# Moving the attention mask conversion from the Pool engine to ScalarE, and regrouping the per-tile x and mask loads on the SP queue

A Trainium2 kernel in raw Bass, reviewed for correctness before it was run.

## The reference

~~~python
import numpy as np
import jax
import jax.numpy as jnp
def _softmax(x, axis=-1):
    return jax.nn.softmax(x, axis=axis)
def _gelu(x):
    return jax.nn.gelu(x, approximate=True)
def _silu(x):
    return jax.nn.silu(x)
def _sigmoid(x):
    return jax.nn.sigmoid(x)
def _layernorm(x, axis=-1, eps=1e-05):
    m = jnp.mean(x, axis=axis, keepdims=True)
    v = jnp.var(x, axis=axis, keepdims=True)
    return (x - m) / jnp.sqrt(v + eps)
def _scatter_add(tgt, idx, src, axis=0):
    return tgt.at[idx].add(src)
def _segment_sum(src, seg, n):
    return jax.ops.segment_sum(src, seg, n)
kernel_name = 'mk_xattn_ffn_d1_seqx_r2_cb70ed'
def setup_inputs(seed: int=0):
    np.random.seed(seed)
    _w = jnp.asarray
    def _rec_inputs():
        import jax
        import jax.numpy as jnp
        _rk = jax.random.key(seed)
        x = -0.0002928 + 1 * jax.random.normal(jax.random.fold_in(_rk, 1), (4, 2048, 512), jnp.float32)
        _lenS = 2048 - jax.random.randint(jax.random.fold_in(_rk, 7), (4,), 0, max(1, 2048 // 4) + 1, jnp.int32)
        _lenS2 = 77 - jax.random.randint(jax.random.fold_in(_rk, 8), (4,), 0, max(1, 77 // 4) + 1, jnp.int32)
        _ctx_1024P = jax.random.normal(jax.random.fold_in(_rk, 11), (4, 16, 512), jnp.float32)
        _ctx_1024c = jax.random.dirichlet(jax.random.fold_in(_rk, 511), 0.3 * jnp.ones((16,), jnp.float32), (4, 77))
        _ctx_1024t = jnp.einsum('bsk,bkd->bsd', _ctx_1024c, _ctx_1024P)
        _ctx_1024t = _ctx_1024t * jax.lax.rsqrt(jnp.mean(jnp.square(_ctx_1024t)) + 1e-12) * 0.953939
        ctx_1024 = -1.39393e-06 + 0.999914 * (_ctx_1024t + 0.3 * jax.random.normal(jax.random.fold_in(_rk, 611), (4, 77, 512), jnp.float32))
        _validS = jnp.arange(2048)[None, :] < _lenS[:, None]
        _validS2 = jnp.arange(77)[None, :] < _lenS2[:, None]
        _causal = jnp.tril(jnp.ones((2048, 2048), dtype=bool))
        mask_1x1xSxS2_bk0 = jnp.logical_not(jnp.broadcast_to(_validS2[0:1, None, None, :], (1, 1, 2048, 77)))
        return (x, ctx_1024, mask_1x1xSxS2_bk0)
    x, ctx_1024, mask_1x1xSxS2_bk0 = _rec_inputs()
    def _L0_xattn_setup():
        import jax, jax.numpy as jnp
        import numpy as np
        D_MODEL = 512
        NUM_HEADS = 16
        D_K = D_MODEL // NUM_HEADS
        B, L = (2, 1024)
        NEG = -1000000000.0
        def _split_heads(x):
            b, l, _ = x.shape
            return x.reshape(b, l, NUM_HEADS, D_K).transpose(0, 2, 1, 3)
        key = jax.random.key(seed)
        ks = jax.random.split(key, 11)
        s = 1.0 / np.sqrt(D_MODEL)
        inp = {'Q': jax.random.normal(ks[0], (B, L, D_MODEL), jnp.float32), 'K': jax.random.normal(ks[1], (B, L, D_MODEL), jnp.float32), 'V': jax.random.normal(ks[2], (B, L, D_MODEL), jnp.float32), 'mask': jnp.tril(jnp.ones((L, L), bool))[None, None], 'Wq': jax.random.normal(ks[3], (D_MODEL, D_MODEL), jnp.float32) * s, 'bq': jnp.zeros((D_MODEL,), jnp.float32), 'Wk': jax.random.normal(ks[4], (D_MODEL, D_MODEL), jnp.float32) * s, 'bk': jnp.zeros((D_MODEL,), jnp.float32), 'Wv': jax.random.normal(ks[5], (D_MODEL, D_MODEL), jnp.float32) * s, 'bv': jnp.zeros((D_MODEL,), jnp.float32), 'Wo': jax.random.normal(ks[6], (D_MODEL, D_MODEL), jnp.float32) * s, 'bo': jnp.zeros((D_MODEL,), jnp.float32)}
        return inp
    _L0_xattn_all = _L0_xattn_setup()
    _L0_xattn_in = {k: v for k, v in _L0_xattn_all.items() if k in ('Wq', 'bq', 'Wk', 'bk', 'Wv', 'bv', 'Wo', 'bo')}
    del _L0_xattn_all
    def _L0_ffn_setup():
        import jax, jax.numpy as jnp
        import numpy as np
        BLOCK = 16
        _GRID = jnp.array([0.0, 0.5, 1.0, 1.5, 2.0, 3.0, 4.0, 6.0], dtype=jnp.float32)
        _MID = jnp.array([0.25, 0.75, 1.25, 1.75, 2.5, 3.5, 5.0], dtype=jnp.float32)
        def fp4_quant_dequant(x):
            shape = x.shape
            xb = x.reshape(shape[:-1] + (shape[-1] // BLOCK, BLOCK))
            scale = jnp.max(jnp.abs(xb), axis=-1, keepdims=True) / 6.0
            scale = jnp.maximum(scale, jnp.float32(1e-12))
            xn = xb / scale
            idx = jnp.searchsorted(_MID, jnp.abs(xn))
            q = _GRID[idx] * jnp.sign(xn) * scale
            return q.reshape(shape)
        def fp4_linear(x, w):
            xq = fp4_quant_dequant(x)
            wq = fp4_quant_dequant(w)
            return jnp.einsum('bsk,nk->bsn', xq, wq)
        key = jax.random.key(seed)
        k1, k2, k3, k4 = jax.random.split(key, 4)
        H, I = (512, 1408)
        x = jax.random.normal(k1, (4, 2048, H), dtype=jnp.float32)
        w_gate = jax.random.normal(k2, (I, H), dtype=jnp.float32) * 0.02
        w_up = jax.random.normal(k3, (I, H), dtype=jnp.float32) * 0.02
        w_down = jax.random.normal(k4, (H, I), dtype=jnp.float32) * 0.02
        return {'x': x, 'w_gate': w_gate, 'w_up': w_up, 'w_down': w_down}
    _L0_ffn_all = _L0_ffn_setup()
    _L0_ffn_in = {k: v for k, v in _L0_ffn_all.items() if k in ('w_gate', 'w_up', 'w_down')}
    del _L0_ffn_all
    return {'x': x, 'ctx_1024': ctx_1024, 'mask_1x1xSxS2_bk0': mask_1x1xSxS2_bk0, 'L0_xattn_Wq': _L0_xattn_in['Wq'], 'L0_xattn_bq': _L0_xattn_in['bq'], 'L0_xattn_Wk': _L0_xattn_in['Wk'], 'L0_xattn_bk': _L0_xattn_in['bk'], 'L0_xattn_Wv': _L0_xattn_in['Wv'], 'L0_xattn_bv': _L0_xattn_in['bv'], 'L0_xattn_Wo': _L0_xattn_in['Wo'], 'L0_xattn_bo': _L0_xattn_in['bo'], 'L0_ffn_w_gate': _L0_ffn_in['w_gate'], 'L0_ffn_w_up': _L0_ffn_in['w_up'], 'L0_ffn_w_down': _L0_ffn_in['w_down']}
def reference(x, ctx_1024, mask_1x1xSxS2_bk0, L0_xattn_Wq, L0_xattn_bq, L0_xattn_Wk, L0_xattn_bk, L0_xattn_Wv, L0_xattn_bv, L0_xattn_Wo, L0_xattn_bo, L0_ffn_w_gate, L0_ffn_w_up, L0_ffn_w_down):
    import jax
    import jax.numpy as jnp
    def _L0_xattn_ref(Q, K, V, mask, Wq, bq, Wk, bk, Wv, bv, Wo, bo):
        import jax, jax.numpy as jnp
        import numpy as np
        D_MODEL = 512
        NUM_HEADS = 16
        D_K = D_MODEL // NUM_HEADS
        B, L = (2, 1024)
        NEG = -1000000000.0
        def _split_heads(x):
            b, l, _ = x.shape
            return x.reshape(b, l, NUM_HEADS, D_K).transpose(0, 2, 1, 3)
        q = _split_heads(Q @ Wq.T + bq)
        k = _split_heads(K @ Wk.T + bk)
        v = _split_heads(V @ Wv.T + bv)
        scores = jnp.einsum('bhqd,bhkd->bhqk', q, k) / jnp.sqrt(jnp.float32(D_K))
        scores = jnp.where(mask, scores, NEG)
        probs = jax.nn.softmax(scores, axis=-1)
        attn = jnp.einsum('bhqk,bhkd->bhqd', probs, v)
        b, h, l, dk = attn.shape
        o_in = attn.transpose(0, 2, 1, 3).reshape(b, l, D_MODEL)
        return o_in @ Wo.T + bo
    def _L0_ffn_ref(x, w_gate, w_up, w_down):
        import jax, jax.numpy as jnp
        import numpy as np
        BLOCK = 16
        _GRID = jnp.array([0.0, 0.5, 1.0, 1.5, 2.0, 3.0, 4.0, 6.0], dtype=jnp.float32)
        _MID = jnp.array([0.25, 0.75, 1.25, 1.75, 2.5, 3.5, 5.0], dtype=jnp.float32)
        def fp4_quant_dequant(x):
            shape = x.shape
            xb = x.reshape(shape[:-1] + (shape[-1] // BLOCK, BLOCK))
            scale = jnp.max(jnp.abs(xb), axis=-1, keepdims=True) / 6.0
            scale = jnp.maximum(scale, jnp.float32(1e-12))
            xn = xb / scale
            idx = jnp.searchsorted(_MID, jnp.abs(xn))
            q = _GRID[idx] * jnp.sign(xn) * scale
            return q.reshape(shape)
        def fp4_linear(x, w):
            xq = fp4_quant_dequant(x)
            wq = fp4_quant_dequant(w)
            return jnp.einsum('bsk,nk->bsn', xq, wq)
        gate = fp4_linear(x, w_gate)
        y = fp4_linear(x, w_up)
        h = jax.nn.silu(gate) * y
        return fp4_linear(h, w_down)
    x = x + _L0_xattn_ref(_layernorm(x, axis=-1), ctx_1024, ctx_1024, mask_1x1xSxS2_bk0, L0_xattn_Wq, L0_xattn_bq, L0_xattn_Wk, L0_xattn_bk, L0_xattn_Wv, L0_xattn_bv, L0_xattn_Wo, L0_xattn_bo)
    x = x + _L0_ffn_ref(_layernorm(x, axis=-1), L0_ffn_w_gate, L0_ffn_w_up, L0_ffn_w_down)
    return x
_drawn_inputs = setup_inputs
def setup_inputs(seed=0):
    import zlib
    import numpy as np
    out = dict(_drawn_inputs(seed))
    spreads = {'L0_xattn_bq': (0.0, 0.313),
     'L0_xattn_bk': (0.0, 0.8),
     'L0_xattn_bv': (0.0, 0.1),
     'L0_xattn_bo': (0.0, 0.1)}
    factors = {}
    for name, (base, spread) in spreads.items():
        noise = np.random.default_rng([zlib.crc32(name.encode()), seed]).standard_normal(out[name].shape)
        drawn = base * np.exp(spread * noise) if base else spread * noise
        out[name] = jnp.asarray(drawn.astype(out[name].dtype))
    for name, factor in factors.items():
        out[name] = (out[name] * factor).astype(out[name].dtype)
    return out
~~~

## The kernel before

This version passed the check below.

Parts that the change does not touch are left out, as marked.

~~~python
from contextlib import ExitStack
import concourse.bass as bass
from concourse import mybir
ALU = mybir.AluOpType
ACT = mybir.ActivationFunctionType
AX_X = mybir.AxisListType.X
F32 = mybir.dt.float32
BF16 = mybir.dt.bfloat16
U32 = mybir.dt.uint32
P = 128
BANK = 512
QUAD = 32
FP4_BLOCK = 16
LN_EPS = 1e-5
SCALE_FLOOR = 1e-12
MASKED = -float(2 ** 60)
EXPONENT_BITS = 0x7F800000
MAGIC = 1.5 * 2 ** 22
TIES_DOWN = 1.0 + 2.0 ** -22
def at_least(eng, sem, value):
    if not isinstance(value, int) or value > 0:
        eng.wait_ge(sem, value)
class Steps:
# ... lines 24 to 35 left out
    def restart(self):
        if self.count:
            self.eng.wait_ge(self.sem, self.count)
            self.eng.sem_clear(self.sem)
        self.count, self.last = 0, None
def xattn_fp4_ffn_kernel(nc, x, ctx, mask, wq, bq, wk, bk, wv, bv, wo, bo, w_gate, w_up, w_down, out):
    BATCH, SEQ, D = x.shape
    KEYS = ctx.shape[1]
    INNER = w_gate.shape[0]
    DK = 32
    HEADS = D // DK
    KC = D // P
    IC = INNER // P
    GH = P // DK
    GROUPS = HEADS // GH
    GW = GH * KEYS
    PC = 3
    PW = -(-GW // PC)
    P_OFF = [min(c * PW, GW - PW) for c in range(PC)]
    NPC = GROUPS * PC
    TILES = BATCH * SEQ // P
    TPB = SEQ // P
    CHUNKS = 4
    CW = INNER // CHUNKS
    HALF = INNER // 2
    SM_SCALE = float(DK) ** -0.5
    HI, LO = 0, 1
    PRODUCTS = [(HI, HI), (HI, LO), (LO, HI)]
    h_fills = [range(c, min(c + 4, IC)) for c in range(0, IC, 4)]
    x_t = x.rearrange("b (t p) d -> (b t) p d", p=P)
    out_t = out.rearrange("b (t p) d -> (b t) p d", p=P)
    mask_t = mask.rearrange("a b (t p) k -> (a b t) p k", p=P)
    k_scratch = nc.dram_tensor("k_scratch", [BATCH, P, 2 * GROUPS * GW], BF16, kind="Internal").ap()
    v_scratch = nc.dram_tensor("v_scratch", [BATCH, PW, 2 * PC * D], BF16, kind="Internal").ap()
    with ExitStack() as es:
        def sb(name, shape, dt=F32):
            return es.enter_context(nc.sbuf_tensor(name, shape, dt))
        def sem(name):
            return es.enter_context(nc.semaphore(name))
        bank = [es.enter_context(nc.psum_tensor(f"bank{n}", [P, BANK], F32)) for n in range(8)]
# ... lines 76 to 82 left out
        wdT = sb("wdT", [P, 2, IC, D], BF16)
        k_cur = sb("k_cur", [P, 2, GROUPS, GW], BF16)
        v_cur = sb("v_cur", [P, 2, PC, D], BF16)
        ident = sb("ident", [P, P])
        ident_b = sb("ident_b", [P, P], BF16)
        ones_b = sb("ones_b", [3 * QUAD, P], BF16)
        bq3 = sb("bq3", [3 * QUAD, D], BF16)
        bk_col = sb("bk_col", [P, GROUPS])
        bv_col = sb("bv_col", [P, KC])
        bv_rep = sb("bv_rep", [P, 2, KC, P], BF16)
# ... lines 93 to 95 left out
        xnT = sb("xnT", [P, 2, KC, P], BF16)
        qT = sb("qT", [P, 2, GROUPS, P], BF16)
        mask_raw = sb("mask_raw", [P, KEYS], mask.dtype)
        mask_b = sb("mask_b", [P, KEYS], BF16)
        neg_max = sb("neg_max", [P, HEADS])
        exp_bias = sb("exp_bias", [P, HEADS])
# ... lines 102 to 125 left out
        spare = wguT[:].rearrange("p a b c d -> p (a b c d)")
        k_room, c_room, v_room = BATCH * 2 * GROUPS * GW, 2 * KC * BATCH * 2 * KEYS, 2 * PC * D
        k_all = spare[:, 0:k_room].rearrange("p (b s g h k) -> p b s g h k", b=BATCH, s=2, g=GROUPS, h=GH)
        ctxT = spare[:, k_room:k_room + c_room].rearrange(
            "p (s c b r k) -> p s c b r k", s=2, c=KC, b=BATCH, r=2)
        v_st = [spare[:, k_room + c_room + n * v_room:k_room + c_room + (n + 1) * v_room].rearrange(
            "p (s c d) -> p s c d", s=2, c=PC) for n in range(2)]
# ... lines 133 to 138 left out
        v_masked = [x1_new[0:PW, :], x1_cur[0:PW, :]]
        assert (h_room.shape[1] >= 3 * KC * D + D + D // 2 and BATCH == 4
                and k_room + c_room + 2 * v_room <= 4 * KC * INNER)
        (wk_loaded, ctx_loaded, wv_loaded, wq_loaded, wo_loaded, bias_loaded, bo_loaded, w_loaded,
         kv_stored, kv_loaded, x_loaded, mask_loaded, out_stored) = (sem(n) for n in (
             "wk_loaded ctx_loaded wv_loaded wq_loaded wo_loaded bias_loaded bo_loaded w_loaded "
             "kv_stored kv_loaded x_loaded mask_loaded out_stored").split())
        (consts_done, biases_done, prep_ps, prep_hi, prep_lo, v_mul_done,
         w_exp, w_magic, w_read, w_quant, w_ps, w_hi, w_lo) = (sem(n) for n in (
             "consts_done biases_done prep_ps prep_hi prep_lo v_mul_done "
             "w_exp w_magic w_read w_quant w_ps w_hi w_lo").split())
        (mask_ready, xb_ready, ln1_stats, ln1_rstd, xn_ready, xnT_ps, xnT_hi, xnT_lo, q_ps, qT_hi, qT_lo,
         s_ps, s_max, exp_done, p_ready, pT_ps, pT_hi, pT_lo, oT_ps, oT_hi, oT_lo, o_ps, x1_done, x1_kept,
         ln2_stats, ln2_rstd, xn2_ready, xq_exp, xq_magic, xq_ready, xqT_ps, xqT_hi, xqT_lo) = (
             sem(n) for n in (
                 "mask_ready xb_ready ln1_stats ln1_rstd xn_ready xnT_ps xnT_hi xnT_lo q_ps qT_hi qT_lo "
                 "s_ps s_max exp_done p_ready pT_ps pT_hi pT_lo oT_ps oT_hi oT_lo o_ps x1_done x1_kept "
                 "ln2_stats ln2_rstd xn2_ready xq_exp xq_magic xq_ready xqT_ps xqT_hi xqT_lo").split())
        (gu_ps, tanh_done, h_done, hq_exp, hq_magic, hq_ready, hT_ps, hT_hi, hT_lo, down_done, out_ready,
         dve_step, pool_step) = (sem(n) for n in (
             "gu_ps tanh_done h_done hq_exp hq_magic hq_ready hT_ps hT_hi hT_lo down_done out_ready "
             "dve_step pool_step").split())
        fills = ([("weight", (0, wkT, kc)) for kc in range(KC)] + [("ctx", kc) for kc in range(KC)]
                 + [("weight", (1, wvT, kc)) for kc in range(KC)] + [("keys", g) for g in range(GROUPS)]
                 + [("values", (b, c)) for b in range(BATCH) for c in range(PC)]
                 + [("weight", (2, wqT, kc)) for kc in range(KC)]
                 + [("weight", (3, woT, kc)) for kc in range(KC)] + [("bias", None)])
        first_values = next(n for n, (kind, _) in enumerate(fills) if kind == "values")
        raw_sems = [wk_loaded, wv_loaded, wq_loaded, wo_loaded]
        def tiles(eng, step):
            step(None, None, 0)
            step(None, 0, 1)
            step(0, 1, 2)
            with eng.Fori(1, TILES - 2) as i:
                step(i, i + 1, i + 2)
            step(TILES - 2, TILES - 1, None)
            step(TILES - 1, None, None)
        block = es.enter_context(nc.Block())
        @block.sync
        def _(sp):
            sp.dma_start(attn_raw[0], wk.rearrange("(n p) k -> p n k", p=P)).then_inc(wk_loaded, 16)
            sp.dma_start(ctx_raw, ctx.rearrange("b k d -> k b d")).then_inc(ctx_loaded, 16)
            sp.dma_start(attn_raw[1], wv.rearrange("(n p) k -> p n k", p=P)).then_inc(wv_loaded, 16)
            sp.dma_start(bk_col[:], bk.rearrange("(g p) -> p g", p=P), allow_slow_non_contiguous=True).then_inc(bias_loaded, 16)
            sp.dma_start(bv_col[:], bv.rearrange("(g p) -> p g", p=P), allow_slow_non_contiguous=True).then_inc(bias_loaded, 16)
            for part in range(3):
                sp.dma_start(b_rows[QUAD * part:QUAD * part + 1, :],
                             bq.rearrange("(a d) -> a d", a=1)).then_inc(bias_loaded, 16)
            sp.dma_start(attn_raw[2], wq.rearrange("(n p) k -> p n k", p=P)).then_inc(wq_loaded, 16)
            sp.dma_start(attn_raw[3], wo.rearrange("(n p) k -> p n k", p=P)).then_inc(wo_loaded, 16)
            sp.dma_start(bo_all[:], bo.rearrange("(a d) -> a d", a=1).to_broadcast([P, D])).then_inc(bo_loaded, 16)
            sp.wait_ge(prep_lo, first_values)
            for b in range(BATCH):
                sp.dma_start(k_scratch[b], k_all[:, b].rearrange("p s g h k -> p (s g h k)")).then_inc(kv_stored, 16)
            for b in range(BATCH):
                sp.wait_ge(prep_lo, first_values + PC * (b + 1))
                sp.dma_start(v_scratch[b], v_st[b % 2][0:PW].rearrange("p s c d -> p (s c d)")).then_inc(kv_stored, 16)
            sp.wait_ge(kv_stored, 16 * 2 * BATCH)
            sp.dma_start(k_cur[:].rearrange("p s g w -> p (s g w)"), k_scratch[0]).then_inc(kv_loaded, 16)
            sp.dma_start(v_cur[0:PW].rearrange("p s c d -> p (s c d)"), v_scratch[0]).then_inc(kv_loaded, 16)
            def gate_up_rows(i):
                at_least(sp, w_read, 2 * i)
                sp.dma_start(raw[:, 0:D], w_gate[bass.ds(i * P, P), :]).then_inc(w_loaded, 16)
                sp.dma_start(raw[:, D:2 * D], w_up[bass.ds(i * P, P), :]).then_inc(w_loaded, 16)
            def down_rows(i):
                sp.wait_ge(w_read, 2 * i + 2 * IC)
                sp.dma_start(raw[:], w_down[bass.ds(i * P, P), :]).then_inc(w_loaded, 16)
            gate_up_rows(0)
            with sp.Fori(1, IC) as i:
                gate_up_rows(i)
            with sp.Fori(0, KC) as i:
                down_rows(i)
            def tile_rows(t):
                sp.wait_ge(xn_ready, t)
                sp.wait_ge(xb_ready, t)
                sp.dma_start(x_in, x_t[bass.ds(t, 1)].rearrange("a p d -> (a p) d")).then_inc(x_loaded, 16)
            def mask_rows(t, pos):
                sp.wait_ge(mask_ready, t)
                sp.dma_start(mask_raw[:], mask_t[bass.ds(pos, 1)].rearrange("a p k -> (a p) k")).then_inc(mask_loaded, 16)
            sp.wait_ge(prep_lo, len(fills))
            sp.dma_start(x_in, x_t[0]).then_inc(x_loaded, 16)
            sp.wait_ge(kv_loaded, 32)
            sp.dma_start(mask_raw[:], mask_t[0]).then_inc(mask_loaded, 16)
            with sp.Fori(0, BATCH - 1) as b:
                with sp.Fori(1, TPB) as j:
                    tile_rows(b * TPB + j)
                    mask_rows(b * TPB + j, j)
                tile_rows(b * TPB + TPB)
                sp.wait_ge(oT_ps, b * TPB + TPB)
                sp.dma_start(k_cur[:].rearrange("p s g w -> p (s g w)"),
                             k_scratch[bass.ds(b + 1, 1)].rearrange("a p w -> (a p) w")).then_inc(kv_loaded, 16)
                sp.dma_start(v_cur[0:PW].rearrange("p s c d -> p (s c d)"),
                             v_scratch[bass.ds(b + 1, 1)].rearrange("a p w -> (a p) w")).then_inc(kv_loaded, 16)
                sp.wait_ge(kv_loaded, b * 32 + 64)
                mask_rows(b * TPB + TPB, 0)
            with sp.Fori(1, TPB) as j:
                tile_rows(j + (BATCH - 1) * TPB)
                mask_rows(j + (BATCH - 1) * TPB, j)
        @block.gpsimd
        def _(pool):
            own = Steps(pool, pool_step)
            own.did(pool.memset(ident[:], 0.0))
            own.did(pool.memset(spare[:, 0:k_room].bitcast(U32), 0))
            own.did(pool.memset(bq3[:], 0.0))
            own.did(pool.memset(ones_b[:], 1.0))
            own.did(pool.memset(minus_half[:], -0.5))
            own.did(pool.memset(eps[:], LN_EPS))
            own.did(pool.memset(block_mask, 1.0))
            own.after()
            own.did(pool.affine_select(out=ident[:], in_=ident[:], compare_op=ALU.not_equal, fill=1.0, base=0,
                                       pattern=[[-1, P]], channel_multiplier=1))
            for c in range(PC):
                m = block_mask[:, c, :].rearrange("p (h d) -> p h d", h=GH)
                own.after()
                own.did(pool.affine_select(out=m, in_=m, compare_op=ALU.is_ge, fill=0.0, base=P_OFF[c],
                                           pattern=[[-KEYS, GH], [0, DK]], channel_multiplier=1))
                own.after()
                own.did(pool.affine_select(out=m, in_=m, compare_op=ALU.is_ge, fill=0.0, base=KEYS - 1 - P_OFF[c],
                                           pattern=[[KEYS, GH], [0, DK]], channel_multiplier=-1))
                if c and P_OFF[c] < c * PW:
                    own.after()
                    own.did(pool.affine_select(out=m, in_=m, compare_op=ALU.is_ge, fill=0.0,
                                               base=P_OFF[c] - c * PW, pattern=[[0, GH], [0, DK]],
                                               channel_multiplier=1))
            own.after()
            own.did(pool.tensor_copy(ident_b[:], ident[:]), consts_done, 1)
            own.restart()
            def rsqrt(n, done, value):
                _, mean_var, var_eps, rstd, shift = ln[n]
                own.did(pool.tensor_tensor(var_eps[:], mean_var[:, 1:2], eps[:], ALU.add))
                own.after()
                own.did(pool.tensor_tensor(rstd[:], var_eps[:], minus_half[:], ALU.pow))
                own.after()
                own.did(pool.tensor_scalar(shift[:], mean_var[:, 0:1], rstd[:, 0:1], -1.0, ALU.mult, ALU.mult),
                        done, value)
            def step(f, a, n):
                if n is not None:
                    pool.wait_ge(ln1_stats, n + 1)
                    rsqrt(0, ln1_rstd, n + 1)
                    pool.wait_ge(mask_loaded, n * 16 + 16)
                    at_least(pool, s_ps, n * GROUPS)
                    pool.wait_ge(pool_step, own.count)
                    own.did(pool.tensor_scalar(mask_b[:], mask_raw[:], 1.0, -MASKED, ALU.subtract, ALU.mult),
                            mask_ready, n + 1)
                if a is not None:
                    pool.wait_ge(ln2_stats, a + 1)
                    rsqrt(1, ln2_rstd, a + 1)
                if n is not None:
                    if a is None:
                        pool.wait_ge(prep_lo, len(fills))
                    at_least(pool, x1_done, n)
                    own.did(pool.tensor_tensor(xb, x_in, bo_all[:], ALU.add), xb_ready, n + 1)
                own.restart()
            tiles(pool, step)
        @block.tensor
        def _(pe):
            pe.wait_ge(consts_done, 1)
            waited = set()
            def split_product(dst, left, right, first=True, last=True):
                for n, (i, j) in enumerate(PRODUCTS):
                    ins = pe.matmul(dst, left(i), right(j), start=first and n == 0,
                                    stop=last and n == len(PRODUCTS) - 1)
                return ins
            for n, (kind, what) in enumerate(fills):
                ps = bank[n % 8]
                at_least(pe, prep_lo, n - 7)
                if kind == "weight":
                    which, _, kc = what
                    if which not in waited:
                        waited.add(which)
                        pe.wait_ge(raw_sems[which], 16)
                    for r in range(KC):
                        ins = pe.transpose(ps[:, r * P:(r + 1) * P],
                                           attn_raw[which][:, r, kc * P:(kc + 1) * P], ident[:])
                elif kind == "ctx":
                    if what == 0:
                        pe.wait_ge(ctx_loaded, 16)
                    for b in range(BATCH):
                        ins = pe.transpose(ps[:, b * KEYS:(b + 1) * KEYS],
                                           ctx_raw[:, b, what * P:(what + 1) * P], ident[0:KEYS, 0:KEYS])
                elif kind == "keys":
                    if what == 0:
                        pe.wait_ge(prep_lo, 2 * KC)
                    for kc in range(KC):
                        ins = split_product(ps[:, 0:BATCH * KEYS],
                                            lambda s: wkT[:, s, kc, what * P:(what + 1) * P],
                                            lambda s: ctxT[:, s, kc, :, 0, :], kc == 0, kc == KC - 1)
                elif kind == "values":
                    b, c = what
# ... lines 328 to 342 left out
            def gate_up(i):
                for half in range(2):
                    pe.wait_ge(w_quant, 2 * i + half + 1)
                    at_least(pe, w_lo, 2 * i + half - 1)
                    for kc in range(KC):
                        ins = pe.transpose(bank[half][:, kc * P:(kc + 1) * P],
# ... lines 349 to 363 left out
            def step(f, a, n):
                def gate_up_chunk(c):
                    at_least(pe, h_done, f * CHUNKS + (c - 1))
                    cols = slice(c * CW, (c + 1) * CW)
                    for kc in range(KC):
# ... lines 369 to 386 left out
                if a is not None:
                    pe.wait_ge(qT_lo, a + 1)
                    pe.wait_ge(mask_ready, a + 1)
                    for g in range(GROUPS):
                        ps = ring[g % 3][:, 0:GW]
                        if g == 3:
                            pe.wait_ge(exp_done, a * GROUPS + 1)
                        split_product(ps, lambda s: qT[:, s, g, :], lambda s: k_cur[:, s, g, :], last=False)
                        pe.matmul(ps.rearrange("p (h k) -> p h k", h=GH), ident_b[:],
                                  mask_b[:].unsqueeze(1).to_broadcast([P, GH, KEYS]),
                                  start=False, stop=True).then_inc(s_ps, 1)
                if f is not None:
                    gate_up_chunk(1)
# ... lines 400 to 412 left out
                if a is not None:
                    pe.wait_ge(pT_lo, a * 3 + 3)
                    for g in range(GROUPS):
                        for c in range(PC):
                            ins = split_product(ring[1][:, g * P:(g + 1) * P],
# ... lines 418 to 429 left out
                if f is not None:
                    at_least(pe, out_ready, f)
                    down_part(0)
                    pe.wait_ge(hq_ready, f * 2 + 2)
# ... lines 434 to 437 left out
                if n is not None:
                    pe.wait_ge(xn_ready, n + 1)
                    at_least(pe, x1_done, n)
                    for kc in range(KC):
                        ins = pe.transpose(ring[0][:, kc * P:(kc + 1) * P], xn[:, kc * P:(kc + 1) * P], ident[:])
                    ins.then_inc(xnT_ps, 1)
                    pe.wait_ge(xnT_lo, n + 1)
                    for g in range(GROUPS):
                        dst = ring[1][:, g * P:(g + 1) * P]
                        for kc in range(KC):
# ... lines 448 to 458 left out
        def _(act):
            for n, (kind, what) in enumerate(fills):
# ... lines 461 to 466 left out
                elif kind == "ctx":
                    act.copy(ctxT[:, HI, what], ps[:, 0:BATCH * KEYS].rearrange("p (b k) -> p b k", b=BATCH)
                             .unsqueeze(2).to_broadcast([P, BATCH, 2, KEYS])).then_inc(prep_hi, 1)
                elif kind == "keys":
                    if what == 0:
                        act.wait_ge(bias_loaded, 16 * 5)
                    for h in range(GH):
                        q = slice(h * QUAD, (h + 1) * QUAD)
                        ins = act.activation(k_all[q, :, HI, what, h, :],
                                             ps[q, 0:BATCH * KEYS].rearrange("p (b k) -> p b k", b=BATCH),
                                             ACT.Identity, bias=bk_col[q, what:what + 1])
                    ins.then_inc(prep_hi, 1)
                elif kind == "values":
                    b, c = what
                    if b >= 2 and c == 0:
                        act.wait_ge(kv_stored, 16 * (BATCH + b - 1))
                    act.wait_ge(v_mul_done, b * PC + c + 1)
                    act.copy(v_st[b % 2][0:PW, HI, c, :], v_masked[(b * PC + c) % 2]).then_inc(prep_hi, 1)
                else:
                    pass
            def magic(dst, ready, ready_at, done):
                act.wait_ge(ready, ready_at)
                act.activation(dst, dst, ACT.Relu, bias=-MAGIC, scale=MAGIC).then_inc(done, 1)
            def gate_up(i):
                for half in range(2):
                    magic(hm[:, half * D:(half + 1) * D], w_exp, 2 * i + half + 1, w_magic)
                for half in range(2):
                    act.wait_ge(w_ps, 2 * i + half + 1)
                    act.copy(wguT[:, half, HI, :, bass.ds(i * P, P)],
                             bank[half][:].rearrange("p (k n) -> p k n", k=KC)).then_inc(w_hi, 1)
            def down(i):
                for half in range(2):
                    magic(hm[:, half * HALF:(half + 1) * HALF], w_exp, 2 * i + 2 * IC + half + 1, w_magic)
                for n, ks in enumerate(h_fills):
                    act.wait_ge(w_ps, 3 * i + 2 * IC + n + 1)
                    act.copy(wdT[:, HI, ks.start:ks.stop, bass.ds(i * P, P)],
                             bank[2 + n][:, 0:len(ks) * P].rearrange("p (k n) -> p k n", k=len(ks))).then_inc(w_hi, 1)
            act.wait_ge(kv_stored, 16 * 2 * BATCH)
            gate_up(0)
            with act.Fori(1, IC) as i:
                gate_up(i)
            with act.Fori(0, KC) as i:
                down(i)
            def step(f, a, n):
                def tanh_chunk(c):
                    act.wait_ge(gu_ps, f * CHUNKS + (c + 1))
                    act.activation(tanh_g[:, c % 2, :], gate_ps[c % 2][:, 0:CW], ACT.Tanh, scale=0.5)\
                       .then_inc(tanh_done, 1)
                def h_high(m, slot):
                    act.wait_ge(hT_ps, f * 3 + (m + 1))
                    ks = h_fills[m]
                    act.copy(hT[:, HI, ks.start:ks.stop, :],
                             ring[slot][:, 0:len(ks) * P].rearrange("p (k n) -> p k n", k=len(ks))).then_inc(hT_hi, 1)
                if f is not None:
                    tanh_chunk(0)
                    if not isinstance(f, int) or f > 0:
                        act.wait_ge(out_ready, f)
                        act.dma_start(out_t[bass.ds(f - 1, 1)].rearrange("a p d -> (a p) d"), out_sb)\
                           .then_inc(out_stored, 16)
                if a is not None:
                    for g in range(GROUPS):
                        act.wait_ge(s_max, a * GROUPS + (g + 1))
                        for h in range(g * GH, (g + 1) * GH):
                            c = (h - g * GH) * KEYS
                            ins = act.activation(probs[:, h, :], ring[g % 3][:, c:c + KEYS], ACT.Exp,
                                                 bias=exp_bias[:, h:h + 1], scale=SM_SCALE,
                                                 accum_out=exp_sum[:, h:h + 1])
                        ins.then_inc(exp_done, 1)
                if f is not None:
                    tanh_chunk(1)
                if n is not None:
                    act.wait_ge(ln1_rstd, n + 1)
                    act.activation(xn, x_in, ACT.Identity, bias=ln[0][4][:, 0:1], scale=ln[0][3][:, 0:1])\
                       .then_inc(xn_ready, 1)
                if f is not None:
                    tanh_chunk(2)
                    magic(hm[:, 0:HALF], hq_exp, f * 2 + 1, hq_magic)
                if a is not None:
                    for m in range(NPC // 4):
                        act.wait_ge(pT_ps, a * 3 + (m + 1))
                        act.copy(pT[0:PW, HI, 4 * m:4 * m + 4, :],
                                 ring[(m + 1) % 3][0:PW, :].rearrange("p (c t) -> p c t", c=4)).then_inc(pT_hi, 1)
                if f is not None:
                    tanh_chunk(3)
                if a is not None:
                    act.wait_ge(oT_ps, a + 1)
                    act.copy(oT[:, HI], ring[1][:].rearrange("p (k t) -> p k t", k=KC)).then_inc(oT_hi, 1)
                if f is not None:
                    h_high(0, 2)
                    magic(hm[:, HALF:INNER], hq_exp, f * 2 + 2, hq_magic)
                if a is not None:
                    act.wait_ge(ln2_rstd, a + 1)
                    act.activation(xn2, x1_new[:], ACT.Identity, bias=ln[1][4][:, 0:1], scale=ln[1][3][:, 0:1])\
                       .then_inc(xn2_ready, 1)
                if f is not None:
                    h_high(1, 1)
                    h_high(2, 2)
                if a is not None:
                    magic(xm, xq_exp, a + 1, xq_magic)
                if n is not None:
                    act.wait_ge(xnT_ps, n + 1)
                    act.copy(xnT[:, HI], ring[0][:].rearrange("p (k t) -> p k t", k=KC)).then_inc(xnT_hi, 1)
                    act.wait_ge(q_ps, n + 1)
                    act.copy(qT[:, HI], ring[1][:].rearrange("p (k t) -> p k t", k=KC)).then_inc(qT_hi, 1)
                if a is not None:
                    act.wait_ge(xqT_ps, a + 1)
                    act.copy(xqT[:, HI], ring[2][:].rearrange("p (k t) -> p k t", k=KC)).then_inc(xqT_hi, 1)
                    at_least(act, out_ready, a)
                    act.copy(x1_cur[:], x1_new[:]).then_inc(x1_kept, 1)
            tiles(act, step)
            act.wait_ge(out_ready, TILES)
            act.dma_start(out_t[TILES - 1], out_sb).then_inc(out_stored, 16)
            act.wait_ge(out_stored, 16 * TILES)
        @block.vector
        def _(dve):
            own = Steps(dve, dve_step)
            def low(dst, ps, high, signal, value):
                return own.did(dve.tensor_tensor(dst, ps, high, ALU.subtract), signal, value)
            dve.wait_ge(bias_loaded, 16 * 5)
            dve.wait_ge(consts_done, 1)
            for part in range(3):
                row = slice(QUAD * part, QUAD * part + 1)
                for _ in range(part):
                    own.did(dve.tensor_copy(b_part[row, :], b_rows[row, :]))
                    own.after()
                    own.did(dve.tensor_tensor(b_rows[row, :], b_rows[row, :], b_part[row, :], ALU.subtract))
                    own.after()
                own.did(dve.tensor_copy(bq3[row, :], b_rows[row, :]))
# ... lines 595 to 601 left out
            for n, (kind, what) in enumerate(fills):
                ps = bank[n % 8]
                if kind not in ("values", "bias"):
                    dve.wait_ge(prep_hi, n + 1)
                if kind == "weight":
                    _, dst, kc = what
                    low(dst[:, LO, kc, :], ps[:], dst[:, HI, kc, :], prep_lo, n + 1)
                elif kind == "ctx":
                    low(ctxT[:, LO, what], ps[:, 0:BATCH * KEYS].rearrange("p (b k) -> p b k", b=BATCH)
                        .unsqueeze(2).to_broadcast([P, BATCH, 2, KEYS]), ctxT[:, HI, what], prep_lo, n + 1)
                elif kind == "keys":
                    for h in range(GH):
                        q = slice(h * QUAD, (h + 1) * QUAD)
                        last = own.did(dve.scalar_tensor_tensor(
                            k_all[q, :, LO, what, h, :], ps[q, 0:BATCH * KEYS].rearrange("p (b k) -> p b k", b=BATCH),
                            bk_col[q, what:what + 1], k_all[q, :, HI, what, h, :], ALU.add, ALU.subtract),
                            *((prep_lo, n + 1) if h == GH - 1 else ()))
                elif kind == "values":
# ... lines 620 to 624 left out
                    if b >= 2 and c == 0:
                        dve.wait_ge(kv_stored, 16 * (BATCH + b - 1))
                    own.did(dve.tensor_tensor(
                        v_masked[v % 2].rearrange("p (g d) -> p g d", g=GROUPS),
                        ps[0:PW, :].rearrange("p (g d) -> p g d", g=GROUPS),
                        block_mask[:, c, :].unsqueeze(1).to_broadcast([PW, GROUPS, P]), ALU.mult), v_mul_done, v + 1)
                    if v:
                        values_low(*divmod(v - 1, PC))
                    if v == BATCH * PC - 1:
                        values_low(b, c)
                else:
# ... lines 636 to 641 left out
            def scales(src, sc, gain):
# ... lines 643 to 646 left out
                up = own.did(dve.tensor_scalar(sc[:, 1, 0:nb], sc[:, 0, 0:nb], TIES_DOWN / 6.0, gain * SCALE_FLOOR,
                                               ALU.mult, ALU.max))
                own.did(dve.tensor_scalar(sc[:, 2, 0:nb], sc[:, 0, 0:nb], -1.0 / (6.0 * gain), -SCALE_FLOOR,
                                          ALU.mult, ALU.min))
                own.after(up)
                return own.did(dve.reciprocal(sc[:, 3, 0:nb], sc[:, 1, 0:nb]))
            def spread(sc, row, nb):
                return sc[:, row, 0:nb].unsqueeze(2).to_broadcast([P, nb, FP4_BLOCK])
            def normalise(src, sc, val, mag, after, exp_sem, exp_at, *read):
                nb = src.shape[-1] // FP4_BLOCK
                own.after(after)
                v = own.did(dve.tensor_tensor(blocks(val), blocks(src), spread(sc, 3, nb), ALU.mult), *read)
                own.after(v)
                own.did(dve.tensor_scalar(mag.bitcast(U32), val.bitcast(U32), EXPONENT_BITS, None,
                                          ALU.bitwise_and), exp_sem, exp_at)
            def round_to_grid(jobs, magic_sem, done, at):
# ... lines 663 to 666 left out
                for n, (val, mag, tot, res, sc) in enumerate(jobs):
                    own.after(marks[n])
                    marks[n] = own.did(dve.scalar_tensor_tensor(tot, mag, MAGIC, tot, ALU.add, ALU.subtract))
                for n, (val, mag, tot, res, sc) in enumerate(jobs):
                    nb = val.shape[-1] // FP4_BLOCK
                    own.after(marks[n])
                    own.did(dve.tensor_tensor(blocks(res), blocks(tot), spread(sc, 2, nb), ALU.mult), done, at(n))
            def half_jobs(width):
                return [tuple(t[:, s * width:(s + 1) * width] for t in (hv, hm, hs, hq)) + (h_sc[:, s],)
# ... lines 676 to 686 left out
            def gate_up_low(i):
                for half in range(2):
                    dve.wait_ge(w_hi, 2 * i + half + 1)
                    cols = bass.ds(i * P, P)
                    low(wguT[:, half, LO, :, cols], bank[half][:].rearrange("p (k n) -> p k n", k=KC),
                        wguT[:, half, HI, :, cols], w_lo, 2 * i + half + 1)
            def down_low(i):
                for n, ks in enumerate(h_fills):
                    dve.wait_ge(w_hi, 3 * i + 2 * IC + n + 1)
                    cols = bass.ds(i * P, P)
                    low(wdT[:, LO, ks.start:ks.stop, cols],
                        bank[2 + n][:, 0:len(ks) * P].rearrange("p (k n) -> p k n", k=len(ks)),
# ... lines 699 to 711 left out
            def step(f, a, n):
                halves = half_jobs(HALF)
                def h_chunk(c):
                    dve.wait_ge(tanh_done, f * CHUNKS + (c + 1))
                    m = own.did(dve.scalar_tensor_tensor(silu2[:, c % 2, :], tanh_g[:, c % 2, :], 1.0,
                                                         gate_ps[c % 2][:, 0:CW], ALU.add, ALU.mult))
                    own.after(m)
                    return own.did(dve.tensor_tensor(h2[:, c * CW:(c + 1) * CW], silu2[:, c % 2, :],
                                                     up_ps[c % 2][:, 0:CW], ALU.mult), h_done, f * CHUNKS + (c + 1))
                def h_normalise(s, ready):
                    own.after(ready)
# ... lines 723 to 739 left out
                if a is not None:
                    for g in range(GROUPS):
                        dve.wait_ge(s_ps, a * GROUPS + (g + 1))
                        hs_g = slice(g * GH, (g + 1) * GH)
                        m = own.did(dve.tensor_reduce(neg_max[:, hs_g],
# ... lines 745 to 752 left out
                if a is not None:
                    dve.wait_ge(exp_done, a * GROUPS + GROUPS)
                    own.did(dve.reciprocal(inv_sum[:], exp_sum[:]))
                    own.after()
# ... lines 757 to 807 left out
_INS = ['x', 'ctx_1024', 'mask_1x1xSxS2_bk0', 'L0_xattn_Wq', 'L0_xattn_bq', 'L0_xattn_Wk', 'L0_xattn_bk',
        'L0_xattn_Wv', 'L0_xattn_bv', 'L0_xattn_Wo', 'L0_xattn_bo', 'L0_ffn_w_gate', 'L0_ffn_w_up', 'L0_ffn_w_down']
_OUTS = [((4, 2048, 512), 'float32')]
def kernel(**inputs):
# ... lines 812 to 817 left out
    for name in _INS:
# ... lines 819 to 822 left out
        args.append(nc.dram_tensor(f"in_{name}_dram", a.shape, _mybir.dt.from_np(a.dtype), kind="ExternalInput").ap())
    for i, (shape, dtype) in enumerate(_OUTS):
        dt = _mybir.dt.from_np(_np.dtype(dtype))
        args.append(nc.dram_tensor(f"out_{i}_dram", shape, dt, kind="ExternalOutput").ap())
# ... lines 827 to 831 left out
~~~

## The change

The change takes the mask-to-bias conversion off Pool, so that Pool's per-tile work is only the two rsqrt chains and the `xb` add. ScalarE now produces `mask_b` with one `Identity` activation, `2^60 * mask - 2^60`, placed right after the LN1 normalise. On SP the waits of a tile are gathered in front, so that the `x_in` and `mask_raw` DMAs are issued back to back. At a batch change the mask load still follows the reload of `k_cur` and `v_cur`, so `mask_ready` still tells PE that the new keys are in place.

~~~diff
--- before.py
+++ after.py
@@ -207,34 +207,39 @@
             with sp.Fori(1, IC) as i:
                 gate_up_rows(i)
             with sp.Fori(0, KC) as i:
                 down_rows(i)
-            def tile_rows(t):
+            def tile_waits(t):
                 sp.wait_ge(xn_ready, t)
                 sp.wait_ge(xb_ready, t)
+            def tile_rows(t):
                 sp.dma_start(x_in, x_t[bass.ds(t, 1)].rearrange("a p d -> (a p) d")).then_inc(x_loaded, 16)
-            def mask_rows(t, pos):
+            def mask_rows(pos):
+                sp.dma_start(mask_raw[:], mask_t[bass.ds(pos, 1)].rearrange("a p k -> (a p) k")).then_inc(mask_loaded, 16)
+            def tile_and_mask(t, pos):
+                tile_waits(t)
                 sp.wait_ge(mask_ready, t)
-                sp.dma_start(mask_raw[:], mask_t[bass.ds(pos, 1)].rearrange("a p k -> (a p) k")).then_inc(mask_loaded, 16)
+                tile_rows(t)
+                mask_rows(pos)
             sp.wait_ge(prep_lo, len(fills))
             sp.dma_start(x_in, x_t[0]).then_inc(x_loaded, 16)
             sp.wait_ge(kv_loaded, 32)
             sp.dma_start(mask_raw[:], mask_t[0]).then_inc(mask_loaded, 16)
             with sp.Fori(0, BATCH - 1) as b:
                 with sp.Fori(1, TPB) as j:
-                    tile_rows(b * TPB + j)
-                    mask_rows(b * TPB + j, j)
+                    tile_and_mask(b * TPB + j, j)
+                tile_waits(b * TPB + TPB)
                 tile_rows(b * TPB + TPB)
                 sp.wait_ge(oT_ps, b * TPB + TPB)
                 sp.dma_start(k_cur[:].rearrange("p s g w -> p (s g w)"),
                              k_scratch[bass.ds(b + 1, 1)].rearrange("a p w -> (a p) w")).then_inc(kv_loaded, 16)
                 sp.dma_start(v_cur[0:PW].rearrange("p s c d -> p (s c d)"),
                              v_scratch[bass.ds(b + 1, 1)].rearrange("a p w -> (a p) w")).then_inc(kv_loaded, 16)
                 sp.wait_ge(kv_loaded, b * 32 + 64)
-                mask_rows(b * TPB + TPB, 0)
+                sp.wait_ge(mask_ready, b * TPB + TPB)
+                sp.dma_start(mask_raw[:], mask_t[0]).then_inc(mask_loaded, 16)
             with sp.Fori(1, TPB) as j:
-                tile_rows(j + (BATCH - 1) * TPB)
-                mask_rows(j + (BATCH - 1) * TPB, j)
+                tile_and_mask(j + (BATCH - 1) * TPB, j)
         @block.gpsimd
         def _(pool):
             own = Steps(pool, pool_step)
             own.did(pool.memset(ident[:], 0.0))
@@ -274,13 +279,8 @@
             def step(f, a, n):
                 if n is not None:
                     pool.wait_ge(ln1_stats, n + 1)
                     rsqrt(0, ln1_rstd, n + 1)
-                    pool.wait_ge(mask_loaded, n * 16 + 16)
-                    at_least(pool, s_ps, n * GROUPS)
-                    pool.wait_ge(pool_step, own.count)
-                    own.did(pool.tensor_scalar(mask_b[:], mask_raw[:], 1.0, -MASKED, ALU.subtract, ALU.mult),
-                            mask_ready, n + 1)
                 if a is not None:
                     pool.wait_ge(ln2_stats, a + 1)
                     rsqrt(1, ln2_rstd, a + 1)
                 if n is not None:
@@ -537,8 +537,12 @@
                 if n is not None:
                     act.wait_ge(ln1_rstd, n + 1)
                     act.activation(xn, x_in, ACT.Identity, bias=ln[0][4][:, 0:1], scale=ln[0][3][:, 0:1])\
                        .then_inc(xn_ready, 1)
+                    act.wait_ge(mask_loaded, n * 16 + 16)
+                    at_least(act, s_ps, n * GROUPS)
+                    act.activation(mask_b[:], mask_raw[:], ACT.Identity, bias=MASKED, scale=-MASKED)\
+                       .then_inc(mask_ready, 1)
                 if f is not None:
                     tanh_chunk(2)
                     magic(hm[:, 0:HALF], hq_exp, f * 2 + 1, hq_magic)
                 if a is not None:
~~~

## The check

The check is the build for the chip, then a run in the instruction-level simulator with its race detector on. The run must end, and the outputs must be finite and agree with the reference within bounds. The ways it can end:

A. it passes
B. a data race: two accesses to the same memory (SBUF, PSUM or DRAM) that nothing orders, a PSUM bank conflict among them
C. a semaphore race: a wait that different increments can meet, or an increment or clear that is not ordered with a wait and can change what the wait sees
D. deadlock or hang: instructions wait on each other for ever, whether the build finds the cycle, the simulator stops, or the run times out
E. NaN or inf turns up in an output or on the way
F. wrong values: finite, but they differ from the reference by more than the check allows
G. a read of memory that was never written or still holds another tile's data, or an access out of bounds
H. the build refuses the kernel: no space, an operand or instruction that the hardware rules do not allow, or a check of the builder such as low-precision accumulation
I. the chip stops the program with an error

## The review, before the run

**Greatest risk: the new wait in ScalarE's queue at a batch change.** Pool used to stand at `mask_loaded` without holding up attention. ScalarE also carries work for the current tile `a`, so what follows the new wait in its program matters. TPB = 2048/128 = 16 and TILES = 64.

The order in ScalarE's `step(f, a, n)` is:
- the exps of `a`, then `tanh_chunk(1)`;
- `xn` of `n`;
- `act.wait_ge(mask_loaded, n * 16 + 16)`;
- the mask activation, then `tanh_chunk(2)`;
- the copies into `pT[0:PW, HI, ...]` that raise `pT_hi` for `a`.

An ordinary trip, n = 1: SP needs `xn_ready`, `xb_ready` and `mask_ready` at 1. All three come from step 0. The DMA brings `mask_loaded` to 32, and `s_ps >= 4` is met by the scores of a = 0, which PE issues earlier in the step. Nothing blocks.

The trip f = 14, a = 15, n = 16:
- ScalarE waits for `mask_loaded >= 272`.
- SP has issued the initial mask load and 15 from `sp.Fori(1, TPB)`. That is 16 loads, so `mask_loaded` is 256.
- The 17th load stands after `sp.wait_ge(oT_ps, b * TPB + TPB)`, which for b = 0 is `oT_ps >= 16`.
- ScalarE's own `act.wait_ge(oT_ps, a + 1)` shows that `oT_ps` rises once per tile. The 16th increment is therefore tile 15's attention output.
- PE computes that output after `pe.wait_ge(pT_lo, a * 3 + 3)`, that is 48. `pT_lo` is the residual against the HI half, so it needs tile 15's `pT_hi` increments.
- Those increments come from the ScalarE copies that stand behind the mask wait.

The cycle is ScalarE → `mask_loaded` 272 → SP → `oT_ps` 16 → PE → `pT_lo` 48 → `pT_hi` → ScalarE. ScalarE's queue is strict FIFO (the Trainium skill, "TensorE: Matmul & The Clock Gate"), so the copies cannot pass the wait. The DVE lines that raise `pT_lo` are not shown, but `pT[HI]` has no other visible producer.

The old version avoided this. Pool needed nothing after its mask wait until LN2 of `a`, which itself follows `oT_ps`.

**`mask_raw`.** The DMA writes it and ScalarE reads it. `sp.wait_ge(mask_ready, t)` precedes each overwrite and `mask_loaded` precedes each read. Ordered, with one mask DMA in flight at a time.

**`mask_b`.** ScalarE writes it after `at_least(act, s_ps, n * GROUPS)`, when all score matmuls of n-1 are done. PE reads it after `mask_ready >= a + 1`. Ordered both ways.

**`k_cur`/`v_cur`.** The chain `kv_loaded` → mask DMA → `mask_loaded` → `mask_ready` → PE is intact. The `oT_ps` wait protects the old contents, so it cannot simply be dropped.

**`x_in`.** `xn_ready` and `xb_ready` still gate the overwrite. Splitting `tile_waits` from `tile_rows` keeps that order, and the extra `mask_ready` wait within a batch is met by step t-1.

**Pool.** `own.restart()` still drains and clears `pool_step`. `xb` still follows `ln1_stats`, hence `x_loaded`, and `x1_done`. No remaining Pool access relied on the removed waits.

**Numerics.** `Identity(2^60 * m - 2^60)` gives 0 or -2^60 exactly for m in {0, 1}, the same as `(m - 1) * 2^60`. Both values are exact in BF16.

**Build.** A float bias is already used in `magic`, and `mask_b` lies in SBUF. An integer mask as activation input is a small doubt only.

**PSUM.** The change touches no bank.

The place that deserves the least trust is `act.wait_ge(mask_loaded, n * 16 + 16)` at n = 16, set against SP's `oT_ps` wait. Tiles before it run normally, so the run should stop there with no wrong value first.

Chances: A 2%, B 1%, C 1%, D 93%, E 0%, F 1%, G 0%, H 2%, I 0%.

Forecast: D

## The result

The version deadlocked.

~~~text
DeadlockException: Deadlock detected!
simulate(): machine quiescent with 46 timeline(s) still parked — deadlock:
  core 0 I-1369: parked on DeviceAcquire { device: Engine { engine: PE, component: WAIT_STAGE }, role: OTHER, parts: DeviceParts { mask: 65535, mode: 0 } }
  core 0 I-1369: parked on SemWait { wait: SyncWait { sync_type: semaphore, id: 143, ant_name: Some("pT_lo"), wait_mode: sem_ge_reg, wait_value: None, wait_reg: Some("PE_tmp_1366") }, receive_overhead_ns: 29 }
  core 0 I-1370: parked on DeviceAcquire { device: Engine { engine: PE, component: WAIT_STAGE }, role: OTHER, parts: DeviceParts { mask: 65535, mode: 0 } }
  core 0 I-1371: parked on DeviceAcquire { device: Engine { engine: PE, component: WAIT_STAGE }, role: OTHER, parts: DeviceParts { mask: 65535, mode: 0 } }
  core 0 I-1372: parked on DeviceAcquire { device: Engine { engine: PE, component: WAIT_STAGE }, role: OTHER, parts: DeviceParts { mask: 65535, mode: 0 } }
  core 0 I-1373: parked on DeviceAcquire { device: Engine { engine: PE, component: WAIT_STAGE }, role: OTHER, parts: DeviceParts { mask: 65535, mode: 0 } }
  core 0 I-1374: parked on DeviceAcquire { device: Engine { engine: PE, component: WAIT_STAGE }, role: OTHER, parts: DeviceParts { mask: 65535, mode: 0 } }
  core 0 I-1375: parked on DeviceAcquire { device: Engine { engine: PE, component: WAIT_STAGE }, role: OTHER, parts: DeviceParts { mask: 65535, mode: 0 } }
  core 0 I-1376: parked on DeviceAcquire { device: Engine { engine: PE, component: WAIT_STAGE }, role: OTHER, parts: DeviceParts { mask: 65535, mode: 0 } }
  core 0 I-1386: parked o
~~~

## The repair

A later version passed the same check. Against the failing version:

~~~diff
--- before.py
+++ after.py
@@ -532,22 +532,18 @@
                                                  bias=exp_bias[:, h:h + 1], scale=SM_SCALE,
                                                  accum_out=exp_sum[:, h:h + 1])
                         ins.then_inc(exp_done, 1)
                 if f is not None:
                     tanh_chunk(1)
                 if n is not None:
                     act.wait_ge(ln1_rstd, n + 1)
                     act.activation(xn, x_in, ACT.Identity, bias=ln[0][4][:, 0:1], scale=ln[0][3][:, 0:1])\
                        .then_inc(xn_ready, 1)
-                    act.wait_ge(mask_loaded, n * 16 + 16)
-                    at_least(act, s_ps, n * GROUPS)
-                    act.activation(mask_b[:], mask_raw[:], ACT.Identity, bias=MASKED, scale=-MASKED)\
-                       .then_inc(mask_ready, 1)
                 if f is not None:
                     tanh_chunk(2)
                     magic(hm[:, 0:HALF], hq_exp, f * 2 + 1, hq_magic)
                 if a is not None:
                     for m in range(NPC // 4):
                         act.wait_ge(pT_ps, a * 3 + (m + 1))
                         act.copy(pT[0:PW, HI, 4 * m:4 * m + 4, :],
                                  ring[(m + 1) % 3][0:PW, :].rearrange("p (c t) -> p c t", c=4)).then_inc(pT_hi, 1)
                 if f is not None:
@@ -571,18 +567,23 @@
                     act.wait_ge(xnT_ps, n + 1)
                     act.copy(xnT[:, HI], ring[0][:].rearrange("p (k t) -> p k t", k=KC)).then_inc(xnT_hi, 1)
                     act.wait_ge(q_ps, n + 1)
                     act.copy(qT[:, HI], ring[1][:].rearrange("p (k t) -> p k t", k=KC)).then_inc(qT_hi, 1)
                 if a is not None:
                     act.wait_ge(xqT_ps, a + 1)
                     act.copy(xqT[:, HI], ring[2][:].rearrange("p (k t) -> p k t", k=KC)).then_inc(xqT_hi, 1)
                     at_least(act, out_ready, a)
                     act.copy(x1_cur[:], x1_new[:]).then_inc(x1_kept, 1)
+                if n is not None:
+                    act.wait_ge(mask_loaded, n * 16 + 16)
+                    at_least(act, s_ps, n * GROUPS)
+                    act.activation(mask_b[:], mask_raw[:], ACT.Identity, bias=MASKED, scale=-MASKED)\
+                       .then_inc(mask_ready, 1)
             tiles(act, step)
             act.wait_ge(out_ready, TILES)
             act.dma_start(out_t[TILES - 1], out_sb).then_inc(out_stored, 16)
             act.wait_ge(out_stored, 16 * TILES)
         @block.vector
         def _(dve):
             own = Steps(dve, dve_step)
             def low(dst, ps, high, signal, value):
                 return own.did(dve.tensor_tensor(dst, ps, high, ALU.subtract), signal, value)
~~~

## Which parts matter

Each of these was run through the same check:

- only the part of the repair at lines 541 to 544 (from `act.wait_ge(mask_loaded, n * 16 + 16)`) of the failing version: deadlocked, as before
- only the part of the repair at lines 580 to 580 (from `tiles(act, step)`) of the failing version: failed with a data race ("RaceCondition: Single-core race (core 0) / READ(mask_raw) without proper synchronization with prior op WRITE(mask_raw) that updates mask_loaded to 32, but this READ only waited on mask_loaded >= 16. The prior op is SDMA packets on HWDGE queue of SP (qSPDynamicHW) engines 0,1,2,3,4,5,6,7,8,9,10,11,12,13,14,15 (#50 on engine 0). / Prior Instruction I-146 :  SP DMACopy out=[dt.uint8@mask_raw_set:[[77, 128], [1, 77]], R64[SP_bcreg0_lo:SP_bcreg0_hi]] in=[dt.uint8@in_mask_1x1xSxS2_bk0_dram_set:R[SP_tmp_144][[77, 128], [1, 77]], R64[SP_bcreg0_lo:SP_bcreg0_hi]] ")

## Why

The fault is where `act.wait_ge(mask_loaded, n * 16 + 16)` stands in ScalarE's program, set against a wait that SP already had.

Code order in ScalarE's `step(f, a, n)`: first the exps of `a`, then `xn` of `n`, then the `mask_loaded` wait and the mask activation, then `tanh_chunk(2)`. Only after these come the `NPC // 4` = 3 copies into `pT[0:PW, HI, ...]` that raise `pT_hi` for `a`. Code order in SP at a batch change: `tile_rows`, then `sp.wait_ge(oT_ps, b * TPB + TPB)`, then the `k_cur` and `v_cur` loads, then the mask load. Code order in PE: `pe.wait_ge(pT_lo, a * 3 + 3)`, then the probability-times-value products, whose result ScalarE awaits through `oT_ps`.

TPB = 16. From n = 1 to n = 15 SP holds each mask load only for `xn_ready`, `xb_ready` and `mask_ready` from earlier steps. In the step f = 14, a = 15, n = 16 this happens:

- SP has issued 1 + 15 mask loads, so `mask_loaded` is 256. ScalarE waits for 272.
- SP's 17th mask load stands behind `oT_ps` >= 16, that is, tile 15's attention output.
- PE issues that output only after `pT_lo` >= 48.
- `pT_lo` needs tile 15's `pT_hi`. Those copies stand behind ScalarE's wait.

Each wait holds the next, and no printed line of another engine breaks the ring. The tool shows PE parked on `pT_lo`, which is one link of it.

In the version before, Pool held the mask wait. Pool had already given `ln1_rstd`, and nothing behind its wait at n = 16 was needed for `oT_ps` >= 16.

The repair moves the four mask lines to the end of ScalarE's step, behind the `pT` and `oT` copies of `a`. Tile 15's copies then run, `oT_ps` reaches 16, SP loads the keys and the mask, and ScalarE finds 272. The PE scores of tile 16 come in the next step, so `mask_ready` 17 is not late. This cures the cycle and does not merely silence the check. The repaired version passed.

The two runs of parts show that the move is one unit:

- Removing the middle block alone leaves no increment of `mask_ready`, so `pe.wait_ge(mask_ready, a + 1)` cannot be met even at a = 0. It still deadlocks, by reasoning for this second cause; its message is not printed.
- Adding the end block alone converts each mask twice. The first conversion of tile 0 lets SP overwrite `mask_raw`. The second waits again only for 16 while the load that makes 32 is in flight. That is the printed race, and it stopped the run too early to test the batch change.

The SP regrouping (`tile_waits`, `tile_and_mask`) has nothing to do with it: the passing version keeps it, and the mask load at a batch change stood behind the same `oT_ps` wait before it. The moved `at_least(act, s_ps, n * GROUPS)` was no part of the cycle either: at n = 16 it wants 64, and the exps of a = 15 in front of it already followed those scores. The choice of ScalarE and the arithmetic of the activation also stay unchanged.

Not settled: the log is cut off and prints neither the awaited value nor the trip, nor the parked ScalarE and SP instructions. The DVE lines that raise `pT_lo` and the PE line that raises `oT_ps` are left out above. That the first stop is at n = 16 follows from the counts, not from the message.

## On a chip

It would hang on a chip as well: the ring consists of semaphore waits and of the order of each engine's program, and ScalarE's queue is strict FIFO by the Trainium skill's page "TensorE: Matmul & The Clock Gate", so the `pT` copies cannot pass the wait. The skill's "Debugging Trainium Hangs" lists unsatisfiable semaphore waits as a cause of hangs, which end in `NRT_TIMEOUT` or status 1204; no chip run is shown.

## The review in hindsight

The review was right, and the tool's parked `pT_lo` wait is a link of the cycle it named.

The deciding step was to ask what else stands behind the new wait: "ScalarE also carries work for the current tile `a`, so what follows the new wait in its program matters." It then tested an ordinary trip, found it free, and went on to the first batch change, where SP's mask load has a different predecessor. With 16 loads issued and a 17th behind `oT_ps >= 16`, the ring closed on paper.

It also explained why the same wait had been harmless on Pool, which separates the move from the wait itself. It marked the left-out DVE lines as an inference. The closing of the `mask_raw` and `mask_b` orderings, and of the SP regrouping, agrees with the repair, which passed with the same waits around the moved activation and with the regrouping unchanged.

## What to carry to other kernels

When work moves from one engine to another, list what stands behind its waits in the new engine's program, and check whether the awaited event needs any of it. Do this separately for trips with an extra dependency, such as a batch change: here the ordinary trips ran free by count and the trip with the `oT_ps` wait closed the cycle. Move a wait, its instruction and its increment together: one half alone deadlocked and the other half alone raced.
